# A change to a kernel

A Trainium2 kernel in raw Bass. Each change is traced through the code before it is run; then its result is given, and at the end why.

## The inputs

From the reference program:

~~~python
kernel_name = 'mk_gnn_ffn_d4_gnn_r16_3dbe13'
~~~

The reference program's inputs, by name, type and shape:

~~~text
x: float32 [3125, 256]
src: int32 [50000]
dst: int32 [50000]
edge_attr_3: float32 [50000, 3]
L0_gnn_W0: float32 [256, 256]
L0_gnn_b0: float32 [256]
L0_gnn_g0: float32 [256]
L0_gnn_beta0: float32 [256]
L0_gnn_W1: float32 [256, 256]
L0_gnn_b1: float32 [256]
L0_gnn_g1: float32 [256]
L0_gnn_beta1: float32 [256]
L0_ffn_gate_w: float32 [256, 8]
L0_ffn_gate_b: float32 [8]
L0_ffn_w1: float32 [8, 256, 1024]
L0_ffn_b1: float32 [8, 1024]
L0_ffn_w2: float32 [8, 1024, 256]
L0_ffn_b2: float32 [8, 256]
L1_gnn_W1: float32 [256, 512]
L1_gnn_b1: float32 [512]
L1_gnn_g1: float32 [512]
L1_gnn_be1: float32 [512]
L1_gnn_W2: float32 [512, 512]
L1_gnn_b2: float32 [512]
L1_gnn_g2: float32 [512]
L1_gnn_be2: float32 [512]
L1_gnn_W3: float32 [512, 256]
L1_gnn_b3: float32 [256]
L1_ffn_Wg: float32 [256, 8]
L1_ffn_bg: float32 [8]
L1_ffn_bias: float32 [8]
L1_ffn_W1: float32 [8, 256, 512]
L1_ffn_b1: float32 [8, 512]
L1_ffn_W2: float32 [8, 512, 256]
L1_ffn_b2: float32 [8, 256]
L2_gnn_W: float32 [256, 256]
L2_gnn_a_src: float32 [8, 32]
L2_gnn_a_dst: float32 [8, 32]
L2_gnn_edge_W: float32 [256, 3]
L2_gnn_edge_b: float32 [256]
L2_gnn_bias: float32 [256]
L2_ffn_Wr: float32 [256, 8]
L2_ffn_br: float32 [8]
L2_ffn_W1: float32 [8, 256, 256]
L2_ffn_b1: float32 [8, 256]
L2_ffn_g1: float32 [8, 256]
L2_ffn_be1: float32 [8, 256]
L2_ffn_m1: float32 [8, 256]
L2_ffn_v1: float32 [8, 256]
L2_ffn_W2: float32 [8, 256, 256]
L2_ffn_b2: float32 [8, 256]
L2_ffn_g2: float32 [8, 256]
L2_ffn_be2: float32 [8, 256]
L2_ffn_m2: float32 [8, 256]
L2_ffn_v2: float32 [8, 256]
L2_ffn_Wo: float32 [8, 256, 256]
L2_ffn_bo: float32 [8, 256]
L3_gnn_W: float32 [256, 256]
L3_gnn_att_src: float32 [4, 64]
L3_gnn_att_dst: float32 [4, 64]
L3_gnn_bias: float32 [256]
L3_ffn_Wg: float32 [256, 8]
L3_ffn_bg: float32 [8]
L3_ffn_W1: float32 [8, 256, 512]
L3_ffn_b1: float32 [8, 512]
L3_ffn_W2: float32 [8, 512, 256]
L3_ffn_b2: float32 [8, 256]
~~~

## The kernel

This version passes the check below. Parts that the changes do not touch are left out, as marked.

~~~python
import numpy as np
import concourse.bass as bass
from concourse import mybir
F32, I32, BF16 = mybir.dt.float32, mybir.dt.int32, mybir.dt.bfloat16
ALU, ACT, AX = mybir.AluOpType, mybir.ActivationFunctionType, mybir.AxisListType
ds = bass.ds
P = 128
NODES, D = 3125, 256
B = 125
NBLK = NODES // B
EDGES = 50000
EC = EDGES // B
SC = -(-EDGES // P)
HEAD = 48
EXP = 8
URS = {0: 512, 1: 256, 3: 256}
UNITS = {0: EXP, 1: (2 * NODES + EXP * (URS[1] - 1)) // URS[1], 3: (2 * NODES + EXP * (URS[3] - 1)) // URS[3]}
STEPS = {l: -(-NODES // URS[l]) for l in URS}
SPARE = max(UNITS[l] * URS[l] for l in URS)
CLEAR = 4 * P
assert SPARE % CLEAR == 0
CAP = 489
TU = 5
NTMIN = EDGES // P + NBLK
NT = 416
EU = 8
EG = EU // 2
assert NTMIN <= NT and NT % EU == 0 and EC % EU == 0
PF = 8
RT = 16
NBANK = 8
BW = RT + RT // NBANK
BIG = float(2.0 ** 100)
XW = NBLK * D
# ... lines 35 to 37 left out
C_ID, C_IOTA, C_STRICT, C_UPTO, C_ONE, C_TILE, C_EPS = 0, 128, 256, 381, 506, 634, 1050
C_SPARE, C_STEP = 1054, 1079
C_ROW = C_STEP + max(STEPS.values())
C_BELOW = C_ROW + 1
# ... lines 42 to 57 left out
def col_at(name):
    at = 0
    for n, w in COLS:
        if n == name:
            return at
        at += w
# ... lines 64 to 66 left out
        self.eng, self.sem, self.n, self.i, self.per, self.k = eng, sem, 0, None, 0, 0
    def enter(self, i, per):
        self.i, self.per, self.k = i, per, 0
# ... lines 70 to 75 left out
    def link(self, ins):
        if self.i is None:
            self.n += 1
        else:
            self.k += 1
        ins.then_inc(self.sem, 1)
        self.eng.wait_ge(self.sem, self.value())
# ... lines 83 to 85 left out
class Mem:
# ... lines 87 to 91 left out
    def sb(self, name, shape, dtype):
        return self.nc.alloc_sbuf_tensor(self.name(name), shape, dtype)
    def psum(self, name):
        return self.nc.alloc_psum_tensor(self.name(name), [P, 512], F32)
    def sem(self, name):
        return self.nc.alloc_semaphore(self.name(name))
def build(nc, a, out, upto=99):
    m = Mem(nc)
    sb = m.sb
    m.X = sb("x_res", [B, XW], F32)
    m.bufa = sb("bufa", [P, BUFW], F32)
    m.bufb = sb("bufb", [P, BUFW], F32)
    m.cst = sb("cst", [P, C_END], F32)
    m.rows = sb("rows", [P, ROWN], F32)
    m.cols = sb("cols", [P, COLN], F32)
    m.lists = {k: sb(f"list_{k}", [P, NT * PF], F32) for k in ("src", "dst")}
    m.blk = {"dst": sb("blk_dst", [1, NT], I32)}
    m.banks = {k: sb(f"banks_{k}", [1, NT // RT * BW], I32) for k in ("src", "dst")}
    m.quads = sb("quads", [1, NT // EG * (EG + 1)], I32)
    m.ends = {k: sb(f"ends_{k}", [1, 32], I32) for k in ("src", "dst")}
    m.fresh = sb("fresh", [P, NT], F32)
    m.slots = sb("slots", [P, NT], I32)
    m.seg = sb("seg", [P, 64], F32)
# ... lines 115 to 132 stand in the diff
    load(nc, m)
    bin_slots(nc, m, "src", None)
    bin_slots(nc, m, "dst", "src")
    m.placed = m.moved = 0
    m.block_regs = {}
    X, XN, AGG = m.X, m.bufb[:B, 0:XW], m.bufa
    layernorm(nc, m, X[:], XN, meanwhile(m, 2))
    for l in range(2):
        store_table(nc, m, XN, m.table, D)
        aggregate(nc, m, "src", m.table, D, True, True, Arena(m.bufb[:, XW:]))
        sage_layer(nc, m, l, XN)
    residual(nc, m, XN)
    if upto >= 1:
        ffn(nc, m, 0, XN)
    if upto >= 2:
        layernorm(nc, m, X[:], XN, fetch_list(m))
        gcn(nc, m, XN)
    if upto >= 3:
        ffn(nc, m, 1, XN)
    if upto >= 4:
        gat(nc, m, 2, XN)
    if upto >= 5:
        ffn(nc, m, 2, XN)
    if upto >= 6:
        gat(nc, m, 3, XN)
    if upto >= 7:
        ffn(nc, m, 3, XN)
# ... lines 160 to 163 left out
            def _(sp):
                sp.dma_start(out.rearrange("(t p) w -> p t w", p=B),
                             m.X[:, :].rearrange("p (t w) -> p t w", w=D)).then_inc(stored, 16)
                sp.wait_ge(stored, 16)
def load(nc, m):
    with nc.cleanup_on_exit():
        loaded = m.sem("loaded")
        with nc.Block() as block:
            @block.sync
            def _(sp):
                sp.dma_start(m.cst[:, :], m.a["consts"]).then_inc(loaded, 16)
                sp.dma_start(m.rows[:, :], m.a["rows"]).then_inc(loaded, 16)
                sp.dma_start(m.cols[:, :], m.a["cols"]).then_inc(loaded, 16)
                sp.dma_start(m.X[:, :].rearrange("p (t w) -> p t w", w=D),
# ... lines 178 to 190 stand in the diff
    def also(block):
        r0 = m.placed
        m.placed = r0 + rounds
        sent = m.sem("sent")
        block.gpsimd(lambda pool: scatter_records(pool, m, "dst", r0 * EU, m.placed * EU, sent))
    return also
def fetch_list(m):
    def also(block):
        assert m.placed == EC // EU
        listed = m.sem("listed")
        @block.sync
        def _(sp):
            sp.dma_start(m.lists["dst"][:, :], m.ldram["dst"][0:P * NT, :].rearrange("(p c) f -> p (c f)", p=P)
                         ).then_inc(listed, 16)
            sp.wait_ge(listed, 16)
    return also
def move_records(m, tiles):
    def also(block):
# ... lines 209 to 212 left out
        def _(pool):
            for c in range(c0, c0 + tiles):
                pool.indirect_dma_start(
                    out=m.lsorted, out_offset=bass.IndirectOffsetOnAxis(ap=m.slots[:, c:c + 1], axis=0),
                    in_=m.lists["dst"][:, c * PF:(c + 1) * PF], in_offset=None).then_inc(moved, 16)
            pool.wait_ge(moved, 16 * tiles)
    return also
def bin_slots(nc, m, key, other_list):
    count_degree = key == "dst"
    rows, cols = (B, EC) if key == "dst" else (P, SC)
    inputs = ("dst", "src") if key == "dst" else ("by_src", "by_src_dst")
    with nc.cleanup_on_exit():
        sb, sem = m.sb, m.sem
        wa = m.bufa[:rows, :]
        names = ["key", "hi", "lo", "onehot", "scan", "tmp", "rank", "zero", "slot"]
        W = {n: wa[:, i * cols:(i + 1) * cols] for i, n in enumerate(names)}
        keyi = wa[:, 9 * cols:10 * cols].bitcast(I32)
        othi = wa[:, 10 * cols:11 * cols].bitcast(I32)
        iq = wa[:, 11 * cols:12 * cols].bitcast(I32)
        iq2 = wa[:, 12 * cols:13 * cols].bitcast(I32)
# ... lines 233 to 239 stand in the diff
        cnt, base, ti = cnt[:rows], base[:rows], ti[:rows]
        tii, none = small[:, 192:192 + NBLK].bitcast(I32), small[:, 224:224 + NBLK]
        ohl = sb("ohl", [B, 2, 5, B], BF16)
        ohh = sb("ohh", [B, 2, 5, NBLK], BF16)
        blkall = sb("blkall", [P, NT], F32)
        blkf = blkall[0:1, :]
        banki = wa[0:1, 17 * cols:17 * cols + NT].bitcast(I32)
# ... lines 247 to 249 left out
        edges_in, filled, steps, counted = sem("edges_in"), sem("filled"), sem("steps"), sem("counted")
# ... lines 251 to 254 left out
        zeros = m.bufb[:, 6750:6750 + CLEAR // P * D]
        sent, listed, slotted, packed = sem("sent"), sem("listed"), sem("slotted"), sem("packed")
        with nc.Block() as block:
            @block.sync
            def _(sp):
# ... lines 260 to 263 left out
                if clear_tokens:
                    sp.wait_ge(blank, 1)
                    for u in range(SPARE // CLEAR):
                        sp.dma_start(m.tokens[u * CLEAR:(u + 1) * CLEAR, :].rearrange("(t p) w -> p t w", p=P),
                                     zeros.rearrange("p (t w) -> p t w", w=D)).then_inc(tokens_clear, 16)
                sp.wait_ge(filled, 1)
                sp.dma_start(m.ldram[key][0:P * NT, :].rearrange("(p c) f -> p (c f)", p=P), fill).then_inc(prefilled, 16)
# ... lines 271 to 274 left out
                if clear_tokens:
                    sp.wait_ge(tokens_clear, 16 * (SPARE // CLEAR))
                if other_list:
                    sp.wait_ge(sent, 16 * (SC - HEAD))
                    sp.dma_start(m.lists[other_list][:, :],
                                 m.ldram[other_list][0:P * NT, :].rearrange("(p c) f -> p (c f)", p=P)
# ... lines 281 to 283 left out
            def _(pool):
                if other_list:
                    scatter_records(pool, m, other_list, HEAD, SC, sent)
                else:
                    pool.wait_ge(prefilled, 16)
                    pool.wait_ge(packed, 2)
                    pool.wait_ge(slotted, 1)
                    scatter_records(pool, m, key, 0, HEAD, sent)
            @block.tensor
            def _(pe):
# ... lines 294 to 297 left out
                if count_degree:
                    pe.matmul(pd[:B, 0:NBLK], m.cst[:B, C_ONE:C_ONE + B], W["zero"][:, 0:NBLK], start=True,
                              stop=True, skip_group_check=True)
                    with pe.Fori(0, EC // 10) as i:
# ... lines 302 to 308 left out
            def _(v):
                c = Chain(v, steps)
                link = c.link
                fv = fill.rearrange("p (c f) -> p c f", f=PF)
# ... lines 313 to 320 left out
                link(v.memset(pay, 0.0))
                v.wait_ge(edges_in, 48 if key == "dst" else 32)
                link(v.tensor_copy(W["key"], keyi))
                link(v.tensor_scalar(W["hi"], W["key"], float(B), None, ALU.is_ge))
                for b in range(2, NBLK if key == "dst" else NBLK + 1):
                    link(v.scalar_tensor_tensor(W["hi"], W["key"], float(B * b), W["hi"], ALU.is_ge, ALU.add))
                link(v.scalar_tensor_tensor(W["lo"], W["hi"], -float(B), W["key"], ALU.mult, ALU.add))
                with v.Fori(0, NBLK) as b:
# ... lines 329 to 332 left out
                    link(v.tensor_tensor(W["tmp"], W["onehot"], W["scan"], ALU.mult))
                    link(v.tensor_tensor(W["rank"], W["rank"], W["tmp"], ALU.add))
                c.leave(NBLK)
                v.tensor_scalar(tiles[:rows], cnt, 1.0, None, ALU.mult).then_inc(counted, 1)
                v.memset(none, 0.0)
                if key == "src":
                    v.tensor_copy(payv[:, :, 0].bitcast(I32), othi).then_inc(packed, 1)
                    v.tensor_copy(payv[:, :, 1], W["lo"]).then_inc(packed, 1)
                v.wait_ge(prefixed, 1)
                link(v.tensor_scalar(tot, ps[:, 32:32 + NBLK], 1.0, float(P - 1), ALU.max, ALU.add))
# ... lines 343 to 345 left out
                link(v.tensor_tensor_scan(tstart, tiles, none, 0.0, ALU.add, ALU.add))
                link(v.tensor_tensor(tstart, tstart, tiles, ALU.subtract))
                link(v.tensor_scalar(ti, tstart[:rows], float(P), -1.0, ALU.mult, ALU.add))
                link(v.tensor_tensor(base, ti, ps[:rows, 0:NBLK], ALU.add))
                with v.Fori(0, NBLK) as b:
                    c.enter(b, 2)
                    link(v.tensor_scalar(W["tmp"], W["hi"], iota[:, ds(b, 1)], base[:, ds(b, 1)], ALU.is_equal,
                                         ALU.mult))
                    link(v.tensor_tensor(W["slot"], W["slot"], W["tmp"], ALU.add))
# ... lines 355 to 359 left out
                link(v.tensor_copy(W["tmp"], iq))
                link(v.tensor_copy(W["scan"], iq2))
                link(v.scalar_tensor_tensor(W["slot"], W["tmp"], float(NT), W["scan"], ALU.mult, ALU.add))
                if key == "dst":
                    v.tensor_copy(slot_new, W["slot"])
                else:
                    spare = m.cst[:, C_TILE:C_TILE + SC]
                    link(v.tensor_scalar(W["tmp"], spare, float(P * NT), None, ALU.add))
                    link(v.scalar_tensor_tensor(W["tmp"], W["hi"], float(NBLK), W["tmp"], ALU.is_ge, ALU.mult))
                    link(v.tensor_tensor(W["slot"], W["slot"], W["tmp"], ALU.add))
                    v.tensor_copy(m.slots[:, 0:SC], W["slot"]).then_inc(slotted, 1)
                tile = m.cst[:, C_TILE:C_TILE + NT]
# ... lines 372 to 381 left out
                if key == "dst":
# ... lines 383 to 393 left out
                    link(v.tensor_tensor(small[0:1, 300:300 + NBLK], m.seg[0:1, 0:NBLK], m.seg[0:1, 32:32 + NBLK], ALU.add))
                    link(v.tensor_scalar(small[0:1, 300:300 + NBLK], small[0:1, 300:300 + NBLK], -1.0, None, ALU.add))
                    v.tensor_copy(m.bounds[:, 32:32 + NBLK], small[0:1, 300:300 + NBLK])
                v.memset(endf, float(NT))
# ... lines 398 to 406 left out
                if key == "dst":
                    v.tensor_copy(payv[:, :, 0].bitcast(I32), othi)
                    v.tensor_copy(payv[:, :, 1], W["lo"])
                    v.tensor_copy(payv[:, :, 2:5], attr.rearrange("p (c f) -> p c f", f=3))
                    link(v.memset(payv[:, :, 5:6], 1.0))
                if count_degree:
                    v.sem_inc(hot_used, 2)
                    with v.Fori(0, EC // 10) as i:
# ... lines 415 to 420 left out
                                last = v.tensor_scalar(ohh[:, g, q, :], iota, W["hi"][:, ds(col, 1)], None,
                                                       ALU.is_equal)
                            last.then_inc(hot, 1)
                    v.wait_ge(hot_used, 2 + EC // 5)
# ... lines 425 to 433 stand in the diff
        sem = m.sem
        st = m.small[:B, 0:6 * NBLK]
        f = st.rearrange("p (t s) -> p s t", s=6)
        mean, var, dif, std, inv, nb = [m.small[:B, 200 + 32 * i:200 + 32 * i + NBLK] for i in range(6)]
        steps, var_ready, std_ready = sem("steps"), sem("var_ready"), sem("std_ready")
        with nc.Block() as block:
# ... lines 440 to 442 left out
            def _(v):
                c = Chain(v, steps)
                link = c.link
                with v.Fori(0, NBLK // TU) as i:
                    c.enter(i, 1)
                    for k in range(TU):
                        ins = v.bn_stats(st[:, ds((i * TU + k) * 6, 6)], src[:, ds((i * TU + k) * D, D)])
# ... lines 450 to 461 left out
                with v.Fori(0, NBLK // TU) as i:
                    for k in range(TU):
                        t = i * TU + k
                        v.tensor_scalar(dst[:, ds(t * D, D)], src[:, ds(t * D, D)], inv[:, ds(t, 1)],
                                        nb[:, ds(t, 1)], ALU.mult, ALU.add)
            @block.scalar
            def _(act):
                act.wait_ge(var_ready, 1)
                act.activation(std, var, ACT.Sqrt, bias=m.cst[:B, C_EPS:C_EPS + 1]).then_inc(std_ready, 1)
def store_table(nc, m, src, table, width):
    with nc.cleanup_on_exit():
        stored = m.sem("stored")
        with nc.Block() as block:
            @block.sync
            def _(sp):
                sp.dma_start(table.rearrange("(t p) w -> p t w", p=B),
                             src.rearrange("p (t w) -> p t w", w=width)).then_inc(stored, 16)
                sp.wait_ge(stored, 16)
GROUPS = NT // EG
RING = 4
# ... lines 482 to 511 left out
class Arena:
    def __init__(self, view):
        self.view, self.at = view, 0
    def take(self, parts, shape, dtype=F32):
        n = int(np.prod(shape))
        cols = (n + 1) // 2 if dtype == BF16 else n
        v = self.view[:parts, self.at:self.at + cols]
        self.at += cols
        assert self.at <= self.view.shape[1]
        if dtype == BF16:
            v = v.bitcast(BF16)[:, 0:n]
        if len(shape) == 2:
            v = v.rearrange("p (a b) -> p a b", b=shape[1])
        return v
def fields(m, key):
    return m.lists[key][:, :].rearrange("p (c f) -> p c f", f=PF)
def pool_gathers(pool, m, key, free, unit, table, rows, gathered, stored=None):
    lst = fields(m, key)
    for t in range(NT):
# ... lines 531 to 535 left out
        pool.indirect_dma_start(
            out=rows(t % RT), out_offset=None, in_=table,
            in_offset=bass.IndirectOffsetOnAxis(ap=lst[:, t, 0:1].bitcast(I32), axis=0)).then_inc(gathered[g % RING], 16)
# ... lines 539 to 567 left out
class Banks:
# ... lines 569 to 575 left out
        self.at = [pe.snap(r, min_val=0, max_val=(NBANK - 1) * 512) for r in regs]
    def free_of(self, pe, i, h):
        at = i * BW + RT + h
# ... lines 579 to 581 left out
def aggregate(nc, m, key, table, width, count, clear, space):
# ... lines 583 to 585 left out
    with nc.cleanup_on_exit():
        sem = m.sem
        rows, onehot = space.take(P, [RT, W]), space.take(P, [RT, B])
# ... lines 589 to 591 left out
        cleared, measured, hot_ready = sem("cleared"), sem("measured"), sem("hot_ready")
        summed, taken, free = sem("summed"), sem("taken"), sem("free")
        gathered = [sem(f"gathered{g}") for g in range(RING)]
        with nc.Block() as block:
            @block.vector
            def _(v):
                if count:
                    v.memset(rows[:, :, width:W], 1.0).then_inc(cleared, 1)
                    v.wait_ge(cleared, 1)
# ... lines 601 to 613 left out
            def _(pool):
                pool_gathers(pool, m, key, summed, EG, table, lambda k: rows[:, k, 0:width], gathered)
            @block.scalar
            def _(act):
                act.sem_inc(hot_ready, 2)
                def one_hots(i, g):
                    act_onehots(act, m, lst, i, g, dist, onehot, measured, hot_ready,
                                (summed, i * RT + (g * EG + EG)))
                over_groups(act, (one_hots, 0))
            @block.tensor
            def _(pe):
                if count:
                    pe.wait_ge(cleared, 1)
# ... lines 627 to 641 left out
        self.base, self.first, self.rows = space.take(B, [NT]), space.take(P, [NT]), space.take(P, [NT])
        tables = space.at
        self.at, self.row, self.x, self.y = (space.take(P, [NT]) for _ in range(4))
        self.pick = space.take(B, [2 * GROUPS - 1])
        space.at = tables
        self.lows, self.member, self.parts = (
            space.take(P, [4 * P], BF16), space.take(NBLK, [NT]), space.take(NBLK, [3 * P]))
def quads_of(pe, m, i, g):
# ... lines 650 to 652 left out
    at = (i * RING + g) * (EG + 1)
# ... lines 654 to 656 left out
def aggregate_ranked(nc, m, acc, table, r):
    lst = fields(m, "dst")
    with nc.cleanup_on_exit():
        sem = m.sem
        space, more = Arena(m.bufb), Arena(m.bufa[:, XW:])
        rows, onehot = space.take(P, [RT, D]), space.take(P, [RT, B])
# ... lines 663 to 669 left out
        same = [m.psum(f"same{k}") for k in range(2)]
# ... lines 671 to 673 left out
        compared, lifted, counted, picked, ranked, steps = (
            sem(n) for n in ("compared", "lifted", "counted", "picked", "ranked", "steps"))
# ... lines 676 to 679 left out
        with nc.Block() as block:
            @block.sync
            def _(sp):
                for c in range(NT // EU):
                    if c >= 2:
                        sp.wait_ge(compared, (c - 1) * 2)
                    sp.dma_start(lows[:, c % 2, :], m.lows[c:c + 1, :].broadcast_to([P, EU * P])
                                 ).then_inc(lows_in[c % 2], 16)
                for k in range(2):
                    sp.wait_ge(lows_in[k], 16 * (NT // EU // 2))
            @block.gpsimd
            def _(pool):
                pool_gathers(pool, m, "dst", summed, EG, table, lambda k: rows[:, k, :], gathered)
            @block.vector
            def _(v):
# ... lines 695 to 706 left out
                def compare(i, g):
# ... lines 708 to 712 left out
                    v.tensor_scalar(same[g % 2][:B, :], lows[:B, c % 2, n % 2 * EG * P:(n % 2 + 1) * EG * P],
                                    m.cst[:B, C_ROW:C_ROW + 1], None, ALU.is_equal).then_inc(compared, 1)
# ... lines 715 to 719 left out
                def count(i, g):
# ... lines 721 to 756 left out
            def _(pe):
                pe.sem_inc(summed, RT)
                pe.wait_ge(prepared, 5)
                def products(i, g):
                    at, block_free = quads_of(pe, m, i, g)
# ... lines 762 to 778 left out
def place_ranks(v, m, r, ps, lst, link):
    at, row, x, y = r.at, r.row, r.x, r.y
# ... lines 781 to 806 left out
def token_linear(nc, m, src, wdram, wide, evac, stage_add=None, keep=None, also=None):
    with nc.cleanup_on_exit():
        sb, sem = m.sb, m.sem
# ... lines 810 to 815 left out
        with nc.Block() as block:
# ... lines 817 to 819 left out
            def _(sp):
                sp.dma_start(w[:, :, :], wdram).then_inc(w_in, 16)
                sp.wait_ge(w_in, 16)
            @block.vector
            def _(v):
                v.sem_inc(out_done, TU)
                v.sem_inc(kept, TU)
                def stage(i, k):
                    t = i * TU + k
                    v.wait_ge(turned, t + 1)
                    if stage_add:
                        scale, other, ow = stage_add
                        v.scalar_tensor_tensor(st[:, k, :], other[:, ds(t * ow, D)], scale[:, ds(t, 1)],
                                               src[:, ds(t * D, D)], ALU.mult, ALU.add).then_inc(staged, 1)
                    else:
                        v.tensor_scalar(st[:, k, :], src[:, ds(t * D, D)], 1.0, None, ALU.mult).then_inc(staged, 1)
# ... lines 836 to 849 left out
            def _(act):
                def lift(i, k):
                    t = i * TU + k
                    act.wait_ge(turned, t + (1 + TU))
                    act.wait_ge(product, t + 1)
                    if keep is not None:
                        act.wait_ge(kept, t + 1)
                    act.activation(stT[:, k, :], ps[k][:, 0:2 * B], ACT.Copy).then_inc(lifted, 1)
                over(act, NBLK, TU, (lift, 0))
# ... lines 859 to 878 left out
def norm_linear(nc, m, XN, wdram, wide, evac, keep=None, also=None):
    with nc.cleanup_on_exit():
        sb, sem = m.sb, m.sem
        X = m.X
# ... lines 883 to 896 left out
        with nc.Block() as block:
# ... lines 898 to 900 left out
            def _(sp):
                sp.dma_start(w[:, :, :], wdram).then_inc(w_in, 16)
                sp.wait_ge(w_in, 16)
            @block.vector
            def _(v):
# ... lines 906 to 920 left out
                def norm(t):
                    v.tensor_scalar(XN[:, t * D:(t + 1) * D], X[:, t * D:(t + 1) * D], inv[:, t:t + 1],
# ... lines 923 to 932 left out
            def _(act):
                act.wait_ge(var_ready, 1)
                act.activation(std, var, ACT.Sqrt, bias=m.cst[:B, C_EPS:C_EPS + 1]).then_inc(std_ready, 1)
                for t in range(NBLK):
                    act.wait_ge(turned, t + 1)
                    if t >= TU:
                        act.wait_ge(product, t - TU + 1)
                    act.activation(turned_at(t), ps[t % TU][:, 0:2 * B].rearrange("p (h b) -> p h b", h=2),
                                   ACT.Copy).then_inc(lifted, 1)
            @block.tensor
            def _(pe):
                def transposes(t):
# ... lines 945 to 947 left out
                    for h in range(2):
                        tr = pe.transpose(ps[t % TU][:, h * B:(h + 1) * B], XN[:, t * D + h * P:t * D + (h + 1) * P],
# ... lines 950 to 963 left out
def sage_layer(nc, m, l, XN):
    W = D + 1
    acc = m.bufa[:B, 0:NBLK * W]
    deg = acc.rearrange("p (t w) -> p t w", w=W)[:, :, D]
    rdeg = m.small[:B, 400:400 + NBLK]
    H = m.bufb[:B, XW:2 * XW]
# ... lines 970 to 973 left out
            def _(v):
                c = Chain(v, steps)
                c.link(v.tensor_scalar(rdeg, deg, 1.0, None, ALU.max))
                c.link(v.reciprocal(rdeg, rdeg))
    at = row_at(f"L0_gnn_b{l}")
    bias = m.rows[:B, at:at + D]
    token_linear(nc, m, XN, m.a[f"L0_gnn_W{l}"], D,
# ... lines 981 to 983 left out
    with nc.cleanup_on_exit():
# ... lines 985 to 987 left out
        with nc.Block() as block:
            meanwhile(m, 2)(block)
            @block.vector
            def _(v):
                c = Chain(v, steps)
                hv = H.rearrange("p (t w) -> p t w", w=D)
                c.link(v.tensor_tensor(hv, hv, g.unsqueeze(1).broadcast_to([B, NBLK, D]), ALU.mult))
                v.tensor_tensor(hv, hv, be.unsqueeze(1).broadcast_to([B, NBLK, D]), ALU.add).then_inc(affine, 1)
                v.wait_ge(gate, 1)
                v.tensor_tensor(XN, H, m.bufa[:B, 0:XW], ALU.mult)
            @block.scalar
            def _(act):
                act.wait_ge(affine, 1)
                act.activation(m.bufa[:B, 0:XW], H, ACT.Sigmoid).then_inc(gate, 1)
def residual(nc, m, src):
    with nc.cleanup_on_exit():
        with nc.Block() as block:
            @block.vector
            def _(v):
                v.tensor_tensor(m.X[:, :], m.X[:, :], src, ALU.add)
def spread(ap, n):
    return ap.unsqueeze(2).broadcast_to([ap.shape[0], ap.shape[1], n])
FFN = {0: dict(F=1024, act=ACT.Relu), 1: dict(F=512, act=ACT.Relu), 2: dict(F=256, act=ACT.Relu),
       3: dict(F=512, act=ACT.Gelu)}
def gates(nc, m, l, LG, coef):
    G = NBLK * EXP
    with nc.cleanup_on_exit():
        sem = m.sem
        mx, sm, ix, t1 = [m.small[:B, 600 + 32 * i:600 + 32 * i + NBLK] for i in range(4)]
        w1 = m.small[:B, 730:730 + NBLK]
        E = m.small[:B, 760:760 + G]
        OH = m.small[:B, 960:960 + G]
# ... lines 1020 to 1024 left out
        zero, ucount, ustart, hits = (m.sb(n, [B, w], F32) for n, w in (
            ("zero", NBLK), ("ucount", EXP), ("ustart", EXP), ("hits", UNITS[1] * EXP)))
        posn, kept, away = (m.sb(n, [B, NBLK], F32) for n in ("posn", "kept", "away"))
        uf = m.sb("uf", [1, UNITS[1]], F32)
        ps = m.psum("ps")
        steps, shifted, exped, picked, counted = (sem(n) for n in ("steps", "shifted", "exped", "picked", "counted"))
        UR, NS = URS.get(l), STEPS.get(l)
        with nc.Block() as block:
            @block.vector
            def _(v):
                c = Chain(v, steps)
                link = c.link
                def first_max(values, largest, onehot):
                    link(v.tensor_tensor(a1, values, spread(largest, EXP), ALU.is_equal))
                    link(v.tensor_scalar(a1, a1, -float(EXP), float(EXP), ALU.mult, ALU.add))
# ... lines 1040 to 1051 left out
                                         m.cst[:B, C_STEP:C_STEP + NS].unsqueeze(1).broadcast_to([B, EXP, NS]),
                                         ALU.is_gt))
                    link(v.tensor_reduce(ucount[:, :], h3, AX.X, ALU.add))
                    link(v.tensor_tensor(a2, a2, tot, ALU.subtract))
                    link(v.tensor_tensor(a2, a2, v3(ps[:B, 0:G]), ALU.add))
# ... lines 1057 to 1064 stand in the diff
                    v.wait_ge(exped, 1)
                    link(v.tensor_reduce(sm, ev, AX.X, ALU.add))
                    link(v.reciprocal(sm, sm))
                    if l == 2:
                        v.tensor_tensor(cf, ev, spread(sm, EXP), ALU.mult)
# ... lines 1070 to 1073 left out
                    link(v.tensor_tensor(a1, a2, oh, ALU.mult))
                    link(v.tensor_reduce(posn[:, :], a1, AX.X, ALU.add))
                    link(v.tensor_scalar(kept[:, :], posn[:, :], float(CAP), None, ALU.is_le))
                    link(v.tensor_tensor(t1, mx, sm, ALU.mult))
# ... lines 1078 to 1089 stand in the diff
                link(v.scalar_tensor_tensor(a3, first, -BIG, lg, ALU.mult, ALU.add))
                link(v.tensor_reduce(sm, a3, AX.X, ALU.max))
                first_max(a3, sm, second)
                link(v.tensor_tensor(oh, first, second, ALU.add))
# ... lines 1094 to 1096 left out
                link(v.tensor_scalar(ucount[:, :], ustart[:, :], float(UR), -1.0, ALU.mult, ALU.add))
# ... lines 1098 to 1100 left out
                U = UNITS[l]
# ... lines 1102 to 1117 left out
            def _(act):
                if l in (0, 2):
                    act.wait_ge(shifted, 1)
                    act.activation(E, E, ACT.Exp).then_inc(exped, 1)
                if l == 1:
                    act.wait_ge(shifted, 1)
                    act.activation(t1, t1, ACT.Exp).then_inc(exped, 1)
            @block.tensor
            def _(pe):
                if l != 2:
                    pe.wait_ge(picked, 1)
                    pe.matmul(ps[:B, 0:G], m.cst[:B, C_UPTO:C_UPTO + B], OH, start=True, stop=True)
                    pe.matmul(ps[:B, 256:256 + G], m.cst[:B, C_ONE:C_ONE + B], OH, start=True,
                              stop=True).then_inc(counted, 1)
def ffn(nc, m, l, XN):
    LG = m.small[:B, 0:NBLK * EXP]
    coef = m.small[:B, 200:200 + NBLK * EXP]
    XT = m.bufa[:, 0:2 * NODES]
    gb = m.rows[:B, row_at({0: "L0_ffn_gate_b", 1: "L1_ffn_bg", 2: "L2_ffn_br", 3: "L3_ffn_bg"}[l]):][:, 0:EXP]
    norm_linear(nc, m, XN, m.a[GATES[l]], EXP,
# ... lines 1138 to 1144 left out
                def _(v):
                    lg = LG.rearrange("p (t e) -> p t e", e=EXP)
                    b = m.rows[:B, row_at("L1_ffn_bias"):][:, 0:EXP].unsqueeze(1).broadcast_to([B, NBLK, EXP])
                    v.tensor_tensor(lg, lg, b, ALU.add)
    gates(nc, m, l, LG, coef)
    if l == 2:
        bias_out(nc, m, l, coef, m.X[:, :], False)
# ... lines 1152 to 1163 stand in the diff
            @block.gpsimd
            def _(pool):
                for t in range(NBLK):
# ... lines 1167 to 1176 stand in the diff
        with nc.Block() as block:
            @block.gpsimd
            def _(pool):
# ... lines 1180 to 1186 stand in the diff
            def _(v):
                for g in range(CH):
                    v.wait_ge(arrived[g], 16 * TU * K)
                    for k in range(K):
                        for t in range(g * TU, (g + 1) * TU):
                            w = m.weight[k][:, t:t + 1]
                            x = m.X[:, t * D:(t + 1) * D]
                            if K == 1:
                                v.tensor_scalar(got(t, k), got(t, k), w, None, ALU.mult)
                            else:
                                add = v.scalar_tensor_tensor(x, got(t, k), w, x, ALU.mult, ALU.add)
                        if K == 2 and k == 0:
                            add.then_inc(first_added, 1)
                            v.wait_ge(first_added, g + 1)
def unit_experts(nc, m, l, also=None):
    F, func, U, UR = FFN[l]["F"], FFN[l]["act"], UNITS[l], URS[l]
    FC, TT = F // P, UR // P
    NS = 2 if l == 0 else 3
    with nc.cleanup_on_exit():
        sem = m.sem
        wide, more = Arena(m.bufa), Arena(m.bufb)
# ... lines 1208 to 1223 left out
        with nc.Block() as block:
# ... lines 1225 to 1227 left out
            def _(sp):
                def load_unit(u):
                    k, e = u % NS, expert_of(sp, u)
                    sp.dma_start(xin[k], rows_of(m.tokens, u)).then_inc(rows_in[k], 16)
# ... lines 1232 to 1238 left out
                for u in range(U):
                    sp.wait_ge(y_out, (u + 1) * TT)
                    sp.dma_start(rows_of(m.answers, u), y[u % 2]).then_inc(stored[u % 2], 16)
# ... lines 1242 to 1309 left out
            def _(v):
                for u in range(U):
                    if u >= 2:
                        v.wait_ge(stored[u % 2], 16 * (u // 2))
                    for t in range(TT):
                        n = u * TT + t
                        v.wait_ge(y_ready, n + 1)
                        v.tensor_tensor(y[u % 2][:, t, :], psy[n % 2][:, 0:D], b2[u % NS], ALU.add).then_inc(y_out, 1)
def bias_out(nc, m, l, coef, Y, fresh):
    with nc.cleanup_on_exit():
        sb, sem = m.sb, m.sem
# ... lines 1321 to 1328 left out
            def _(sp):
                sp.dma_start(b2[:, :], m.a[B2S[l]]).then_inc(w_in, 16)
                sp.wait_ge(w_in, 16)
# ... lines 1332 to 1347 left out
            def _(act):
                with act.Fori(0, NBLK // TU) as i:
                    for k in range(TU):
                        act.wait_ge(turned, i * TU + (k + 1 + TU))
                        act.wait_ge(product, i * TU + TU)
                        act.activation(cT[:, k, :], ps[k][:EXP, 0:B], ACT.Copy).then_inc(lifted, 1)
# ... lines 1354 to 1373 left out
        sb, sem = m.sb, m.sem
# ... lines 1375 to 1514 left out
def gcn(nc, m, XN):
# ... lines 1516 to 1519 left out
    with nc.cleanup_on_exit():
        sem = m.sem
        rooted, steps, lifted, turned, sent = (sem(n) for n in ("rooted", "steps", "lifted", "turned", "sent"))
        before, based, tabled, member, expanded = (
            sem(n) for n in ("before", "based", "tabled", "member", "expanded"))
        plow, pb, pt = m.psum("plow"), m.psum("pb"), m.psum("pt")
        pe3 = [m.psum(f"pe{k}") for k in range(3)]
        ahead, base, none, end = (m.small[:B, 600 + 32 * k:600 + 32 * k + NBLK] for k in range(4))
# ... lines 1528 to 1530 left out
        with nc.Block() as block:
            @block.sync
            def _(sp):
                sp.wait_ge(lifted, 1)
                sp.dma_start(m.lows.rearrange("c (t e) -> (c t) e", e=P).rearrange("(q r) e -> r q e", q=4),
                             r.lows[:Q].rearrange("p (q e) -> p q e", e=P)).then_inc(sent, 16)
                sp.wait_ge(sent, 16)
# ... lines 1538 to 1555 left out
            def _(act):
                act.activation(dinv, m.deg, ACT.Sqrt, bias=m.cst[:B, C_ONE:C_ONE + 1]).then_inc(rooted, 1)
                act.wait_ge(turned, 1)
                act.activation(r.lows[:Q], plow[:Q, 0:4 * P], ACT.Copy).then_inc(lifted, 1)
# ... lines 1560 to 1628 left out
            def _(v):
                with v.Fori(0, NBLK // TU) as i:
                    v.wait_ge(turned, i * TU + TU)
                    for k in range(TU):
                        t = i * TU + k
                        v.tensor_scalar(st[:, k, :], src[:, ds(t * width, width)], scale[:, ds(t, 1)], None,
                                        ALU.mult).then_inc(staged, 1)
# ... lines 1636 to 1669 left out
            def _(sp):
                sp.dma_start(w[:, :, :], m.a[wname]).then_inc(w_in, 16)
                sp.wait_ge(w_in, 16)
# ... lines 1673 to 1685 left out
            def _(act):
                act.sem_inc(lifted, 8)
                with act.Fori(0, CH) as c:
                    for half, (t0, tn) in enumerate(HALVES):
                        for f in range(4):
                            hold(act, ready, c * 8 + (half * 4 + f + 1))
                            act.activation(dst[:, ds(c * (TU * B) + (f * NODES + t0 * B), tn * B)],
                                           ps[half * 4 + f][:, 0:tn * B], ACT.Identity,
                                           bias=bias[:, f:f + 1]).then_inc(lifted, 1)
def batch_stats(nc, m, HT, n, bns):
    with nc.cleanup_on_exit():
# ... lines 1697 to 1700 left out
        with nc.Block() as block:
            @block.vector
            def _(v):
                c = Chain(v, steps)
                for ch in range(2 * CH):
                    t0, tn = HALVES[ch % 2]
                    at = (ch // 2) * TU * B + t0 * B
# ... lines 1708 to 1721 left out
            def _(act):
                act.wait_ge(var_ready, 1)
                act.activation(std[:, :], mv[:, :, 1], ACT.Sqrt,
                               bias=m.cst[:, C_EPS:C_EPS + 1]).then_inc(std_ready, 1)
# ... lines 1726 to 1734 left out
            def _(sp):
                sp.dma_start(w[:, :, :], m.a[wname]).then_inc(w_in, 16)
                sp.wait_ge(w_in, 16)
            @block.scalar
            def _(act):
                with act.Fori(0, NBLK // TU) as i:
                    hold(act, product, i * TU + TU)
                    for k in range(TU):
                        for f in range(4):
                            up = act.activation(st[:, k, f * B:(f + 1) * B],
                                                HT[:, ds((i * TU + k) * B + f * NODES, B)], ACT.Relu,
                                                bias=bns[:, 4 + f:5 + f], scale=bns[:, f:f + 1])
                        up.then_inc(staged, 1)
# ... lines 1748 to 1760 left out
            def _(v):
                v.sem_inc(taken, TU)
                with v.Fori(0, NBLK // TU) as i:
                    for k in range(TU):
                        t = i * TU + k
                        v.wait_ge(product, i * TU + (k + 1 + TU))
                        v.tensor_scalar(dst[:, ds(t * wide, wide)], ps[k][:B, 0:wide], dinv[:, ds(t, 1)], None,
                                        ALU.mult).then_inc(taken, 1)
def gat(nc, m, l, XN):
# ... lines 1770 to 1786 left out
    with nc.cleanup_on_exit():
        steps, tables = m.sem("steps"), m.sem("tables")
        ready = m.sem("ready")
        tmp = m.bufb[:B, 0:XW]
        with nc.Block() as block:
            @block.vector
            def _(v):
# ... lines 1794 to 1796 left out
                v.tensor_reduce(asrc, tmp.rearrange("p (q c) -> p q c", c=C), AX.X, ALU.add).then_inc(ready, 1)
# ... lines 1798 to 1805 left out
            def _(sp):
                rowsa = m.tablea[H].rearrange("(t p) w -> p t w", p=B)
                sp.dma_start(rowsa[:, :, 0:D], hb3[:, :, 0:D]).then_inc(tables, 16)
                if l == 2:
                    sp.dma_start(m.lists["dst"][:, :], m.lsorted[0:P * NT, :].rearrange("(p c) f -> p (c f)", p=P)
                                 ).then_inc(tables, 16)
                sp.wait_ge(ready, 1)
                sp.dma_start(rowsa[:, :, D:W], t3(asrc)).then_inc(tables, 16)
                sp.wait_ge(tables, 48 if l == 2 else 32)
# ... lines 1815 to 1856 left out
            def _(act):
                if l == 3:
                    act.wait_ge(squared, 1)
                    act.activation(ss, ss, ACT.Sqrt).then_inc(rooted, 1)
# ... lines 1861 to 1864 left out
        sb, sem, psum = m.sb, m.sem, m.psum
        space = Arena(m.bufb[:, NT * 8:])
        sums, part = (space.take(P, [RT, H]) for _ in range(2))
        rows = Arena(m.bufa[:, NBLK * W:]).take(P, [RT, W])
# ... lines 1869 to 1882 left out
            def _(sp):
                sp.dma_start(ew, m.a["edge_w"]).then_inc(w_in, 16)
                sp.wait_ge(w_in, 16)
                pass_rows(sp, m, rows, gathered, stored)
            @block.gpsimd
            def _(pool):
                pool_gathers(pool, m, "dst", scored, 1, m.tablea[H], lambda k: rows[:, k, :], gathered, stored)
# ... lines 1890 to 1974 left out
        sem = m.sem
        space = Arena(m.bufb[:, NT * 8:])
        sums = space.take(P, [RT, H])
        rows = Arena(m.bufa[:, NBLK * W:]).take(P, [RT, W])
# ... lines 1979 to 1987 left out
            def _(sp):
                pass_rows(sp, m, rows, gathered, stored)
            @block.gpsimd
            def _(pool):
                pool_gathers(pool, m, "dst", scored, 1, m.tablea[H], lambda k: rows[:, k, :], gathered, stored)
# ... lines 1993 to 2034 left out
            def _(act):
                act.sem_inc(lifted, 2)
                def lift(i, g):
                    act.wait_ge(turned, i * RING + (g + 1 + RING))
                    act.wait_ge(spread_done, i * RING + (g + 1))
                    act.activation(onehotT[:, ring(g), :].rearrange("p c e -> p (c e)"), pt[g % 2][:B, 0:EG * P],
                                   ACT.Copy).then_inc(lifted, 1)
                over_groups(act, (lift, 0))
# ... lines 2043 to 2048 left out
        sem = m.sem
        space, rowspace = Arena(m.bufb[:, NT * 8:]), Arena(m.lists["src"])
        spare = spare or space
        up, down = space.take(P, [NT, H]), space.take(P, [NT, H])
# ... lines 2053 to 2056 left out
        R = rowspace.take(NP, [4 * 2, P])
# ... lines 2058 to 2135 left out
            def _(pool):
                for b in range(NBLK):
                    for k, bound in ((2, first_of), (3, last_of)):
                        t = bound(pool, b)
                        o = pool.tensor_copy(of(ends[k], b), low[:, ds(t, 1)].broadcast_to([P, H]))
                o.then_inc(gotten, 1)
                pool.tensor_copy(raised, a3).then_inc(copied, 1)
                pool.tensor_copy(lowered, a3).then_inc(copied, 1)
# ... lines 2144 to 2168 left out
def join_self(nc, m, H, hb3, self_e, acc3):
# ... lines 2170 to 2172 left out
    with nc.cleanup_on_exit():
        top, both = (m.small[:B, 700 + N * k:700 + N * k + N] for k in range(2))
        none = m.small[:B, 1000:1000 + NBLK]
        steps, shifted, exped = m.sem("steps"), m.sem("shifted"), m.sem("exped")
        tmp = m.lists["src"]
# ... lines 2178 to 2199 left out
            def _(act):
                act.wait_ge(shifted, 1)
                act.activation(top, top, ACT.Exp)
                act.activation(self_e, self_e, ACT.Exp).then_inc(exped, 1)
# ... lines 2204 to 2209 left out
        sem = m.sem
        space = Arena(m.bufa[:, NBLK * (D + H):])
        rows, onehot = space.take(P, [RT, D]), space.take(P, [RT, B])
# ... lines 2213 to 2221 left out
            def _(sp):
                for g in range(NT // EG):
                    sp.wait_ge(msg_ready, g + 1)
                    sp.dma_start(rows[:, ring(g % RING), :], m.passed[g].rearrange("p (k w) -> p k w", w=D)
                                 ).then_inc(loaded[g % RING], 16)
# ... lines 2227 to 2336 left out
~~~

## The check

Each version is built for the chip and then run in the instruction-level simulator with its race detector on. The run must end, and the outputs must be finite and agree with the reference within bounds. A version can fail by a data race, a semaphore race, a deadlock, NaN or inf, wrong values, a read of memory that it has not written, or a refusal by the build. The simulator fills memory that was never written with NaN and refuses most reads of bytes that still belong to an earlier tile.

## Change 1, to the kernel above

~~~diff
--- before.py
+++ after.py
@@ -115,18 +115,18 @@
     m.bounds = sb("bounds", [1, 64], I32)
     m.small = sb("small", [P, 1400], F32)
     m.weight = [m.small[:B, 200 + 32 * k:200 + 32 * k + NBLK] for k in range(2)]
-    m.answer_row, m.token_row = ([m.small[:B, at + 32 * k:at + 32 * k + NBLK].bitcast(I32) for k in range(2)]
+    m.answer_row, m.token_row = ([m.small[:, at + 32 * k:at + 32 * k + NBLK].bitcast(I32) for k in range(2)]
                                  for at in (264, 328))
     m.deg = m.small[:B, 1300:1325]
     m.table = nc.dram_tensor("table", (NODES, D), F32, kind="Internal").ap()
     m.table2 = nc.dram_tensor("table2", (NODES, HID), F32, kind="Internal").ap()
     m.tablea = {h: nc.dram_tensor(f"tablea{h}", (NODES, D + h), F32, kind="Internal").ap() for h in (4, 8)}
     m.passed = nc.dram_tensor("passed", (NT // EG, P, EG * D), F32, kind="Internal").ap()
-    m.tokens = nc.dram_tensor("tokens", (SPARE + NODES, D), F32, kind="Internal").ap()
+    m.tokens = nc.dram_tensor("tokens", (SPARE + NODES + 1, D), F32, kind="Internal").ap()
     m.answers = nc.dram_tensor("answers", (SPARE, D), F32, kind="Internal").ap()
     m.units = sb("units", [1, UNITS[1]], I32)
     m.ldram = {k: nc.dram_tensor(f"edges_{k}", (P * NT + n, PF), F32, kind="Internal").ap()
-               for k, n in (("src", NT), ("dst", 0))}
+               for k, n in (("src", NT), ("dst", 1))}
     m.lsorted = nc.dram_tensor("edges_sorted", (2 * P * NT, PF), F32, kind="Internal").ap()
     m.lows = nc.dram_tensor("lows", (NT // EU, EU * P), BF16, kind="Internal").ap()
     m.a = a
@@ -178,13 +178,12 @@
                              m.a["x"].rearrange("(t p) w -> p t w", p=B)).then_inc(loaded, 16)
                 sp.wait_ge(loaded, 64)
 def records(m, key):
-    return m.bufb[:, 0:SC * PF] if key == "src" else m.lists["dst"][:B, 0:EC * PF]
+    return m.bufb[:, 0:SC * PF] if key == "src" else m.lists["dst"][:, 0:EC * PF]
 def scatter_records(pool, m, key, c0, c1, sent):
     pay = records(m, key)
-    rows = pay.shape[0]
     for c in range(c0, c1):
         pool.indirect_dma_start(
-            out=m.ldram[key], out_offset=bass.IndirectOffsetOnAxis(ap=m.slots[:rows, c:c + 1], axis=0),
+            out=m.ldram[key], out_offset=bass.IndirectOffsetOnAxis(ap=m.slots[:, c:c + 1], axis=0),
             in_=pay[:, c * PF:(c + 1) * PF], in_offset=None).then_inc(sent, 16)
     pool.wait_ge(sent, 16 * (c1 - c0))
 def meanwhile(m, rounds):
@@ -233,7 +232,7 @@
         attr = wa[:, 13 * cols:16 * cols]
         slot_new = wa[:, 16 * cols:17 * cols].bitcast(I32)
         pay = records(m, key)
-        payv = pay.rearrange("p (c f) -> p c f", f=PF)
+        payv = pay[:rows].rearrange("p (c f) -> p c f", f=PF)
         fill = m.bufb[:, 3400:3400 + NT * PF]
         small = m.small
         cnt, tot, tiles, tstart, base, ti = [small[:, 32 * i:32 * i + NBLK] for i in range(6)]
@@ -425,9 +424,16 @@
                     v.tensor_copy(m.deg, pd[:B, 0:NBLK])
     if key == "dst":
         with nc.cleanup_on_exit():
+            cleared = m.sem("cleared")
             with nc.Block() as block:
                 @block.vector
                 def _(v):
+                    none = m.cst[:, C_TILE:C_TILE + EC]
+                    for k in range(2):
+                        v.tensor_scalar(m.answer_row[k], none[:, 0:NBLK], 0.0, None, ALU.mult)
+                        v.tensor_scalar(m.token_row[k], none[:, 0:NBLK], 0.0, float(SPARE + NODES), ALU.mult, ALU.add)
+                    v.tensor_scalar(m.slots[:, 0:EC], none, 0.0, float(P * NT), ALU.mult, ALU.add).then_inc(cleared, 1)
+                    v.wait_ge(cleared, 1)
                     v.tensor_copy(m.slots[:B, 0:EC], slot_new)
 def layernorm(nc, m, src, dst, also=None):
     with nc.cleanup_on_exit():
@@ -1057,8 +1063,8 @@
                 def row_of(onehot, k):
                     link(v.tensor_tensor(a1, a2, onehot, ALU.mult))
                     link(v.tensor_reduce(posn[:, :], a1, AX.X, ALU.add))
-                    link(v.tensor_copy(m.answer_row[k], posn[:, :]))
-                    link(v.tensor_copy(m.token_row[k], posn[:, :]))
+                    link(v.tensor_copy(m.answer_row[k][:B], posn[:, :]))
+                    link(v.tensor_copy(m.token_row[k][:B], posn[:, :]))
                 link(v.tensor_reduce(mx, lg, AX.X, ALU.max))
                 if l in (0, 2):
                     v.tensor_tensor(ev, lg, spread(mx, EXP), ALU.subtract).then_inc(shifted, 1)
@@ -1078,12 +1084,12 @@
                     v.tensor_tensor(m.weight[0], kept[:, :], t1, ALU.mult)
                     link(v.tensor_scalar(posn[:, :], posn[:, :], float(CAP), -1.0, ALU.min, ALU.add))
                     link(v.scalar_tensor_tensor(posn[:, :], ix, float(UR), posn[:, :], ALU.mult, ALU.add))
-                    v.tensor_copy(m.answer_row[0], posn[:, :])
+                    v.tensor_copy(m.answer_row[0][:B], posn[:, :])
                     link(v.tensor_tensor(away[:, :], m.cst[:B, C_SPARE:C_SPARE + NBLK], posn[:, :], ALU.subtract))
                     link(v.tensor_scalar(kept[:, :], kept[:, :], -1.0, 1.0, ALU.mult, ALU.add))
                     link(v.tensor_tensor(away[:, :], away[:, :], kept[:, :], ALU.mult))
                     link(v.tensor_tensor(posn[:, :], posn[:, :], away[:, :], ALU.add))
-                    v.tensor_copy(m.token_row[0], posn[:, :])
+                    v.tensor_copy(m.token_row[0][:B], posn[:, :])
                     v.tensor_copy(m.units[0:1, 0:EXP], m.cst[0:1, C_IOTA:C_IOTA + EXP])
                     return
                 first_max(lg, mx, first)
@@ -1152,12 +1158,12 @@
         dense_experts(nc, m, XT, coef, m.X[:, :])
         return
     K = 1 if l == 0 else 2
-    send_tokens(nc, m, K, XN)
+    send_tokens(nc, m, K)
     unit_experts(nc, m, l, meanwhile(m, 22) if l == 0 else move_records(m, NT - m.moved) if l == 1 else None)
     take_answers(nc, m, l, K)
     if l == 0:
         finite_residual(nc, m, m.bufb[:B, 0:XW], meanwhile(m, 5))
-def send_tokens(nc, m, K, XN):
+def send_tokens(nc, m, K):
     with nc.cleanup_on_exit():
         sent = m.sem("sent")
         with nc.Block() as block:
@@ -1167,10 +1173,11 @@
                     for k in range(K):
                         pool.indirect_dma_start(
                             out=m.tokens, out_offset=bass.IndirectOffsetOnAxis(ap=m.token_row[k][:, t:t + 1], axis=0),
-                            in_=XN[:, t * D:(t + 1) * D], in_offset=None).then_inc(sent, 16)
+                            in_=m.bufb[:, t * D:(t + 1) * D], in_offset=None).then_inc(sent, 16)
                 pool.wait_ge(sent, 16 * NBLK * K)
 def take_answers(nc, m, l, K):
-    got = lambda t, k: m.bufb[:B, (k * NBLK + t) * D:(k * NBLK + t + 1) * D]
+    place = lambda t, k: m.bufb[:, (k * NBLK + t) * D:(k * NBLK + t + 1) * D]
+    got = lambda t, k: place(t, k)[:B]
     with nc.cleanup_on_exit():
         arrived = [m.sem(f"arrived{g}") for g in range(CH)]
         first_added = m.sem("first_added")
@@ -1180,7 +1187,7 @@
                 for t in range(NBLK):
                     for k in range(K):
                         pool.indirect_dma_start(
-                            out=got(t, k), out_offset=None, in_=m.answers[0:UNITS[l] * URS[l], :],
+                            out=place(t, k), out_offset=None, in_=m.answers[0:UNITS[l] * URS[l], :],
                             in_offset=bass.IndirectOffsetOnAxis(ap=m.answer_row[k][:, t:t + 1], axis=0)
                         ).then_inc(arrived[t // TU], 16)
             @block.vector
~~~

### Trace

1. The diff, in order.
- `m.answer_row`, `m.token_row` widen from 125 to 128 partitions: `m.small` columns 264-288, 296-320, 328-352, 360-384.
- `m.tokens` gains row SPARE+NODES; `ldram["dst"]` gains row P*NT = 53248.
- `records` for "dst" becomes 128 partitions of `lists["dst"]`, columns 0-3199; `scatter_records` uses 128 slots per column.
- `payv` is cut to `pay[:rows]`.
- The last block of `bin_slots` gets a semaphore `cleared`, four fills of the row tables and a fill of `m.slots[:, 0:400]`.
- `gates` writes `[:B]` of the row tables, in three places.
- `send_tokens` loses XN and scatters `m.bufb[:, t*D:(t+1)*D]` on 128 partitions.
- `take_answers` gathers into 128 partitions through `place`; arithmetic stays on `got`, 125 partitions.

2. The fills. `none = m.cst[:, C_TILE:C_TILE + EC]` is columns 634-1033, inside the 416-column constant that ends at 1050, loaded by `load`. The outputs are 0 for `answer_row`, SPARE+NODES for `token_row` and 53248 for the slots. All lie far below 2^24, so the fp32 arithmetic that the Trainium skill's VectorE page gives is exact. The operands are in SBUF and start at partition 0.

3. Is the slot fill ordered against `v.tensor_copy(m.slots[:B, 0:EC], slot_new)`? The fill does `.then_inc(cleared, 1)` and the engine runs `v.wait_ge(cleared, 1)` before the copy, so partitions 0-124 take real slots after the fill and 125-127 keep 53248. The four earlier fills touch `m.small` alone and are not read in that block. The src scatter that used `m.slots` ended in the preceding block with `pool.wait_ge(sent, ...)`. Ordered.

4. Do partitions 125-127 of the row tables survive until use? `layernorm` takes `m.small[:B, ...]`, `sage_layer` takes `m.small[:B, 400:...]`, and the printed lines of `gates`, `ffn` and `gcn` take `:B`. Some later users are in left-out lines. For ffn 0 the printed writers all stop at partition 124. The indices there are 0 for answers and SPARE+NODES for tokens, which is the last row of the enlarged tensor. In bounds.

5. Are the new record rows written? `link(v.memset(pay, 0.0))` uses the uncut `pay`, now `[128, 3200]` of `lists["dst"]`, so partitions 125-127 hold zeros. `payv` has 125 partitions for dst, matching `othi`, `W["lo"]` and `attr`. For src, rows is 128 and nothing changes. Round 0 scatters columns 0-7, a middle round 25 columns 200-207, the last round columns 392-399. Sources are written in each. The dump row is 53248 and `fetch_list` reads rows 0 to 53247 only.

6. The dump row is shared: in each DMA three partitions write row 53248, and 8 DMAs of a round are issued with one wait at the end. The same holds for tokens: 25 DMAs for K=1, each with three writes to row SPARE+NODES. The Trainium skill's DMA page says that two DMAs are not ordered by sharing a queue, and that a repeated index leaves one writer's data. No printed line reads either row, so the values do not reach the output. The write-write overlap itself is nevertheless unordered. The earlier code gave src padding a different row per column (`spare` plus P*NT) and dropped tokens a row per node. Whether the detector resolves indirect rows this finely is not shown; this stays a possible B.

7. Gathers. `place(t, k)` for K=1 covers bufb columns 0-6399, for K=2 columns 0-12799, which fit since H already used up to 2*XW. Partitions 125-127 read answers row 0, written by unit 0, stored before `unit_experts` ends. `got` returns `[:B]`, so the vector shapes are unchanged. The wait `16 * TU * K` still counts one 16 per DMA. Closed.

8. Source of the token scatter. `m.bufb[:, t*D:(t+1)*D]`, t 0 to 24, spans columns 0-6399 on partitions 125-127. XN is `m.bufb[:B, 0:XW]`, so layernorm, sage and norm_linear never fill those three partitions. Who did before ffn 0?
- `records(m, "src")` is `m.bufb[:, 0:SC * PF]`, SC = 391, so columns 0-3127, memset on 128 partitions.
- `fill = m.bufb[:, 3400:3400 + NT * PF]` is columns 3400-6727, sent whole to DRAM, hence written.
- `zeros` starts at 6750, beyond XW.
- `aggregate` in the sage loop takes `Arena(m.bufb[:, XW:])`, from 6400.
- H is `m.bufb[:B, XW:2 * XW]`.
Columns 3128-3399 on partitions 125-127 have no printed writer.

9. Which transfers meet them? t=0 reads columns 0-255: src records, written. t=12 reads 3072-3327: columns 3128-3327 unwritten, 200 per partition. t=13 reads 3328-3583: columns 3328-3399 unwritten, 72 per partition. t=24 reads 6144-6399, inside fill. So two of 25 transfers read 272 columns on three partitions that no printed line wrote. The old `in_=XN[:, ...]` stopped at partition 124 and never touched them.

10. Could something cover them? `aggregate_ranked` uses `Arena(m.bufb)` from column 0, but it belongs to gcn, after ffn 0. `take_answers` writes 128 partitions, but only after `send_tokens`. The left-out lines 251-254 and 313-320 hold part of the remaining setup of `bin_slots`; they could write the gap, and are not guessed at. The data would land only in the unread dump row, so output values would not reveal it; the read itself is what the check refuses.

11. Weighing. Index tables, slots, records and gathers close. At least two faults remain: the read of unwritten bufb cells at t=12 and t=13 of the first `send_tokens`, fixed on every schedule if no hidden line fills them, and the unordered writes to shared dump rows, met earlier in time but dependent on how the detector sees indirect destinations. The unwritten read ranks first, with real doubt because nothing consumes the dumped data. The forecast is a refusal for reading memory never written.

Verdict before the run: it reads memory that it has not written, or goes out of bounds (chance of passing: 42 in 100).

### Result

The version failed with a data race.

~~~text
RaceCondition: Single-core race (core 0)
WRITE(edges_dst) without proper synchronization with prior op WRITE(edges_dst) that updates sent_64 to 16, but this WRITE only waited on sent_64 >= 0 since its last clear or decrement (2 increments before that are not counted). Both are SDMA packets (numbered per (queue, engine) ring, over the whole run, in the order their producers registered them): prior is packet #391 on SWDGE queue 0 (qPoolDynamic) engine 15; current is packet #392 on SWDGE queue 0 (qPoolDynamic) engine 15: same ring (engine 15), but no packet from #391 up to (not including) #392 carries DMB or WB, and a bit on the later p [cut]
Prior Instruction I-2012 :  PL DMACopy out=[dt.float32@edges_dst_set:[[8, 53249], [1, 8]]] in=[dt.float32@list_dst_8_set:[[3328, 128], [1, 8]], dt.int32@slots_16_set:[[416, 128], [1, 1]], R[Pool_last_index_2010]] queue=qPoolDynamic mode=Copy oob_is_err=True cce_op=AluOpType.bypass single_packet=False ant_dge_precooked=False  update:S[sent_64]+=16
Current Instruction I-2015 :  PL DMACopy out=[dt.float32@edges_dst_set:[[8, 53249], [1, 8]]] in=[dt.float32@list_dst_8_set+8:[[3328, 128], [1, 8]], dt.int32@slots_16_set+1:[[416, 128], [1, 1]], R[Pool_last_index_2013]] queue=qPoolDynamic mode=Copy oob_is_err=True cce_op=AluOpType.bypass single_packet=False ant_dge_precooked=False  update:S[sent_64]+=16
~~~

## Trying a fix

Step 6 found this race: packets #391 and #392, from I-2012 (`slots_16` column 0) and I-2015 (column 1), both write row 53248 of `edges_dst`; `sent_64` is awaited only after the round. The message is cut. A repair needs separate dump rows by transfer and partition; `m.tokens` needs them by `k` too. Step 9's unwritten `bufb` cells also need data.

~~~diff
--- before.py
+++ after.py
@@ -123,9 +123,9 @@
     m.tablea = {h: nc.dram_tensor(f"tablea{h}", (NODES, D + h), F32, kind="Internal").ap() for h in (4, 8)}
     m.passed = nc.dram_tensor("passed", (NT // EG, P, EG * D), F32, kind="Internal").ap()
-    m.tokens = nc.dram_tensor("tokens", (SPARE + NODES + 1, D), F32, kind="Internal").ap()
+    m.tokens = nc.dram_tensor("tokens", (SPARE + NODES + 3 * NT, D), F32, kind="Internal").ap()
     m.answers = nc.dram_tensor("answers", (SPARE, D), F32, kind="Internal").ap()
     m.units = sb("units", [1, UNITS[1]], I32)
     m.ldram = {k: nc.dram_tensor(f"edges_{k}", (P * NT + n, PF), F32, kind="Internal").ap()
-               for k, n in (("src", NT), ("dst", 1))}
+               for k, n in (("src", NT), ("dst", 3 * NT))}
     m.lsorted = nc.dram_tensor("edges_sorted", (2 * P * NT, PF), F32, kind="Internal").ap()
     m.lows = nc.dram_tensor("lows", (NT // EU, EU * P), BF16, kind="Internal").ap()
@@ -430,9 +430,19 @@
                 def _(v):
                     none = m.cst[:, C_TILE:C_TILE + EC]
+                    off = m.small[:, 0:1]
+                    v.memset(m.bufb[:, 0:XW], 0.0)
+                    v.tensor_scalar(off, m.cst[:, C_ID + P - 1:C_ID + P], float(2 * NT), None,
+                                    ALU.mult).then_inc(cleared, 1)
+                    v.wait_ge(cleared, 1)
+                    v.scalar_tensor_tensor(off, m.cst[:, C_ID + P - 2:C_ID + P - 1], float(NT), off,
+                                           ALU.mult, ALU.add).then_inc(cleared, 1)
+                    v.wait_ge(cleared, 2)
                     for k in range(2):
                         v.tensor_scalar(m.answer_row[k], none[:, 0:NBLK], 0.0, None, ALU.mult)
-                        v.tensor_scalar(m.token_row[k], none[:, 0:NBLK], 0.0, float(SPARE + NODES), ALU.mult, ALU.add)
-                    v.tensor_scalar(m.slots[:, 0:EC], none, 0.0, float(P * NT), ALU.mult, ALU.add).then_inc(cleared, 1)
-                    v.wait_ge(cleared, 1)
+                        v.scalar_tensor_tensor(m.token_row[k], none[:, 0:NBLK], float(SPARE + NODES + k * NBLK),
+                                               off.broadcast_to([P, NBLK]), ALU.add, ALU.add)
+                    v.scalar_tensor_tensor(m.slots[:, 0:EC], none, float(P * NT),
+                                           off.broadcast_to([P, EC]), ALU.add, ALU.add).then_inc(cleared, 1)
+                    v.wait_ge(cleared, 3)
                     v.tensor_copy(m.slots[:B, 0:EC], slot_new)
 def layernorm(nc, m, src, dst, also=None):
~~~

If the last two identity columns and `C_TILE` hold what their names suggest, partitions 125 to 127 get offsets 0, 416 and 832, plus the column, so no dump row repeats; 1248 spare rows hold the largest. Waits 1, 2 and 3 order the arithmetic. The fill covers the gap in `bufb` before `layernorm`. The risks are hidden writers of the row tables on those partitions between layers, and left-out constants. Passing is likelier than not. Chance of passing: 71 in 100.

The patched version passed the check.

The run confirms the patch as a whole: it passes the check, and it was not run on a chip. The overlap is removed, given that the left-out constants hold what their names say; no wait is added between scatters and nothing of the change is given up. "awaited only after the round" is false: the wait ends the whole `scatter_records` call, which is 16 DMAs for `meanwhile(m, 2)`. "A repair needs separate dump rows" is too narrow: a wait after each scatter would also order one DMA's write to the row after another's, though not the three writes inside one DMA. "No dump row repeats" holds only up to the wait that ends a group of scatters: a later call of `send_tokens` uses the same token dump rows again, after the earlier call's wait. The `bufb` fill and the token rows were not tested alone, and calling those cells "unwritten" guesses at left-out lines.

## Why change 1 failed

Two GpSimd DMAs that write the same bytes need a wait or an explicit drain between them, or separate rows. The deciding rule is in the message, and the Trainium skill's DMA page agrees: one queue does not order two DMAs' writes.

Before the change the dst scatter took 125 partitions, all with real slots, and the token scatter took real nodes only, so no padding partition wrote anything in these two scatters.

On a chip the race would do no harm: the printed reader takes `m.ldram["dst"][0:P * NT, :]`, which ends at row 53247. Only the checker objects.

The trace in hindsight. Step 6 had the pair and then demoted it: "Whether the detector resolves indirect rows this finely is not shown; this stays a possible B." Step 11 ranked it below the unwritten read although it called it "met earlier in time". The starting kernel already passes with many scatters into `edges_dst` before one wait, so the detector does not treat the whole tensor as one destination. The check fails on a data race whether or not the row is read, and this overlap is certain: the index is a constant in every column and the only wait follows the loop. Step 6 also undercounts: `meanwhile(m, 22)` issues 176 DMAs before its one wait, not 8.

The printed code pointed the same way. The passing src path adds `spare`, drawn from the tile constants that step 6 itself read as a different row per column.

Steps 8 and 9 count correctly: columns 3128-3399 have no printed writer on partitions 125-127, 200 of them in t=12 and 72 in t=13. Whether the check refuses that read was not seen: the race stopped the version first, and the patched version fills those cells with `v.memset(m.bufb[:, 0:XW], 0.0)`.

To carry over. When an indirect scatter is widened with padding partitions, list the row each padding partition gets in every DMA issued before the next wait. A constant dump row shared by several of them is an unordered write for the race detector, even if nothing reads the row.
